# A change to a kernel

A Trainium2 kernel in raw Bass. Each change is traced through the code before it is run; then its result is given, and at the end why.

## The inputs

From the reference program:

~~~python
kernel_name = 'mk_conv_preact_d2_conv_nchw128_1a9ae1'
~~~

The reference program's inputs, by name, type and shape:

~~~text
x: float32 [16, 128, 64, 64]
L0_conv_g_pos: float32 [3, 128, 128, 3, 3]
L0_conv_g_neg: float32 [3, 128, 128, 3, 3]
L0_conv_bias: float32 [128]
L0_conv_input_factor: float32 []
L0_conv_output_factor: float32 []
L1_conv_Wq: float32 [64, 128]
L1_conv_Wk: float32 [64, 128]
L1_conv_Wv: float32 [64, 128]
L1_conv_B: float32 [64, 64]
L1_conv_Wm: float32 [128, 64]
~~~

## The kernel

This version passes the check below. Parts that the changes do not touch are left out, as marked.

~~~python
from contextlib import ExitStack
import concourse.bass as bass
from concourse import mybir
ALU = mybir.AluOpType
ACT = mybir.ActivationFunctionType
F32 = mybir.dt.float32
F16 = mybir.dt.float16
P = 128
B, H, W = 16, 64, 64
NP = 3
IC = 64
GROUP = 4
EPS = 1e-5
ROWS = 16
NG = H // ROWS
PX = ROWS * W
HALF = PX // 2
TP = ROWS // 2
PW = W + 2
STEPS = NG * NP
LAYER2 = 4
LEVELS = 127.0
C = 0.6 / LEVELS
ALPHA = 0.1 * C * C
KAPPA = 1023.0 / (LEVELS + ALPHA * LEVELS ** 3)
WSCALE = 64.0
STEP = 2.0 ** -8
ADC = C * 0.01 / STEP / (KAPPA * WSCALE)
CLIP = 16.0 / STEP
ROUND = 1.5 * 2.0 ** 23
ADC_SCALE = (2 * ADC, ADC, ADC)
ADC_ROUND = (2 * ROUND, ROUND, ROUND)
ADC_CLIP = (2 * CLIP, CLIP, CLIP)
def conv_layers_kernel(nc, x, g_pos, g_neg, bias, in_factor, out_factor, Wq, Wk, Wv, Bm, Wm, out):
# ... lines 35 to 39 left out
    with ctx:
        def sb(name, shape, dt=F32):
            return ctx.enter_context(nc.sbuf_tensor(name, shape, dt))
        def sem(name):
            return ctx.enter_context(nc.semaphore(name))
# ... lines 45 to 47 left out
        fl = sb("fl", [P, H + 2, PW], F16)
        T = [sb(f"T{i}", [P, 2, 4, H // 2, PW], F16) for i in range(2)]
        TH = [t[:, 0] for t in T]
        TL = [t[:, 1] for t in T]
        WH = sb("WH", [P, NP, 3, 4, P], F16)
        WL = sb("WL", [P, NP, 3, 4, P], F16)
        lv = [sb(f"lv{i}", [P, PX]) for i in range(2)]
        nn = sb("nn", [P, PX], F16)
        m2 = sb("m2", [P, HALF])
        u = [sb(f"u{i}", [P, ROWS, W]) for i in range(NP)]
        zf = sb("zf", [P, HALF])
        last_t = T[0][:, :, :, :, :].rearrange("p a b c d -> p (a b c d)")
        last_f = fh[:, :, :].rearrange("p r w -> p (r w)")
        def work(name, dt, size):
            own = sb(name, [P, size], dt)
            half_words = size * (2 if dt == F32 else 1)
            out = [own[:, :]]
            for k in range(1, NG):
                src, at = (last_f, free_f) if name in ("sa", "sb") else (last_t, free_t)
                piece = src[:, at[0]:at[0] + half_words]
                out.append(piece.bitcast(F32) if dt == F32 else piece)
                at[0] += half_words
            return out
# ... lines 71 to 78 left out
        def two(name, shape):
            return [sb(f"{name}{i}", shape) for i in range(2)]
# ... lines 81 to 98 left out
        mhalf = sb("mhalf", [P, 1])
        bcol = sb("bcol", [P, 1])
        inf = sb("inf", [P, 1])
        outf = sb("outf", [P, 1])
        fin = sb("fin", [P, 1])
        CK = P * 9
        gp = x1[:, 0, 0:NP * CK]
        gn = x1[:, 1, 0:NP * CK]
# ... lines 107 to 110 left out
        pairs = [ctx.enter_context(nc.psum_tensor(f"pair{i}", [P, 2, HALF], F32)) for i in range(3)]
        L = [ctx.enter_context(nc.psum_tensor(f"L{i}", [P, HALF], F32)) for i in range(2)]
        banks = [[t[:, :] for t in L]] + [[t[:, 0, :], t[:, 1, :]] for t in pairs]
        loaded = [sem(f"loaded{g}") for g in range(NG)]
        stored = [sem(f"stored{g}") for g in range(NG)]
        g_loaded = [sem(f"g_loaded{i}") for i in range(NP)]
        small_loaded = sem("small_loaded")
        factors_loaded = sem("factors_loaded")
        pads_zero = sem("pads_zero")
        consts_made = sem("consts_made")
        const_step = sem("const_step")
        w_diff = sem("w_diff")
        w_step = sem("w_step")
        w_turned = sem("w_turned")
        w_high = sem("w_high")
        w_done = sem("w_done")
        zeroed = sem("zeroed")
        b_exp = sem("b_exp")
# ... lines 129 to 145 left out
        squared = sem("squared")
        cubed = sem("cubed")
        f_ready = sem("f_ready")
        fh_ready = sem("fh_ready")
        fl_ready = sem("fl_ready")
        th_ready = sem("th_ready")
        tl_ready = sem("tl_ready")
        stats_in = [sem("stats_in0"), sem("stats_in1")]
        aggregated = [sem("aggregated0"), sem("aggregated1")]
        spread = [sem("spread0"), sem("spread1")]
        grouped = [sem("grouped0"), sem("grouped1")]
        gstats = [sem("gstats0"), sem("gstats1")]
        gmean = [sem("gmean0"), sem("gmean1")]
        gvar = [sem("gvar0"), sem("gvar1")]
# ... lines 160 to 179 left out
        second_done = sem("second_done")
        def waits_apart(eng, *waits):
            values = [v if isinstance(v, int) else eng.to_reg(v) for _, v in waits]
            eng.wait_ge(consts_made, 1)
            for (s, _), v in zip(waits, values):
                eng.wait_ge(s, v)
        def turn_bank(n):
            return pairs[n // 2][:, n % 2, :] if n < 6 else L[n % 2][:, :]
        def winograd_rows(eng, f, t, g):
            d = [f[:, g * ROWS + k:g * ROWS + k + ROWS - 1:2, :] for k in range(4)]
            rows = slice(g * TP, (g + 1) * TP)
            eng.tensor_tensor(t[:, 0, rows, :], d[0], d[2], ALU.subtract)
            eng.tensor_tensor(t[:, 1, rows, :], d[1], d[2], ALU.add)
            eng.tensor_tensor(t[:, 2, rows, :], d[2], d[1], ALU.subtract)
            return eng.tensor_tensor(t[:, 3, rows, :], d[3], d[1], ALU.subtract)
        block = ctx.enter_context(nc.Block())
        def nth(image, per_image, m, back=0):
            return image * per_image + (m + 1 - back * per_image)
        def phases(eng, phase):
            phase(0, 0, (False, False, True, True))
            phase(1, 1, (False, True, True, True))
            with eng.Fori(2, B - 3, 2) as p:
                phase(p, 0, (True, True, True, True))
                phase(p + 1, 1, (True, True, True, True))
            phase(B - 2, 0, (True, True, True, True))
            phase(B - 1, 1, (True, True, True, False))
            phase(B, 0, (True, True, False, False))
        @block.sync
        def _(sp):
            def load(image, parity, g):
                cols = slice(g * PX, (g + 1) * PX)
                sp.dma_start(xs[parity][:, cols].rearrange("p (a n) -> p a n", a=1),
                             x_v[:, bass.ds(image, 1), cols]).then_inc(loaded[g], 16)
            def store(image, parity, k):
                sp.wait_ge(second_done, nth(image, NG, k))
                cols = slice(k * PX, (k + 1) * PX)
                sp.dma_start(out_v[:, bass.ds(image, 1), cols],
                             x1[:, parity, cols].rearrange("p (a n) -> p a n", a=1)
                             ).then_inc(stored[k], 16)
            for g in range(NG):
                load(0, 0, g)
            sp.dma_start(inf[:, :], in_factor.partition_broadcast(P)).then_inc(factors_loaded, 16)
            sp.dma_start(bcol[:, :], bias.rearrange("(c a) -> c a", a=1)).then_inc(factors_loaded, 16)
            sp.dma_start(outf[:, :], out_factor.partition_broadcast(P)).then_inc(factors_loaded, 16)
            for i in range(NP):
                sp.dma_start(gp[:, i * CK:(i + 1) * CK], gp_v[:, i, :]).then_inc(g_loaded[i], 16)
                sp.dma_start(gn[:, i * CK:(i + 1) * CK], gn_v[:, i, :]).then_inc(g_loaded[i], 16)
            sp.dma_start(wqk_in[0:IC, :], Wq).then_inc(small_loaded, 16)
            sp.dma_start(wqk_in[IC:P, :], Wk).then_inc(small_loaded, 16)
            sp.dma_start(wv_in[0:IC, :], Wv).then_inc(small_loaded, 16)
            sp.wait_ge(zeroed, 1)
            sp.dma_start(bm_in[0:IC, 0:IC], Bm).then_inc(small_loaded, 16)
            sp.dma_start(bm_in[IC:P, IC:P], Bm).then_inc(small_loaded, 16)
            sp.dma_start(wm_in[:, 0:IC], Wm).then_inc(small_loaded, 16)
            sp.dma_start(wm_in[:, IC:P], Wm).then_inc(small_loaded, 16)
            for g in range(NG - 1):
                sp.wait_ge(stats_in[0], g + 1)
                load(1, 1, g)
            def phase(p, parity, images):
                prev2, prev, cur, nxt = images
                if nxt:
                    if prev:
                        sp.wait_ge(first_done, nth(p - 1, NG, NG - 1))
                    else:
                        sp.wait_ge(stats_in[0], NG)
                    load(p + 1, 1 - parity, NG - 1)
                for g in range(NG):
                    if nxt and g < NG - 1 and not (isinstance(p, int) and p + 2 >= B):
                        sp.wait_ge(first_done, nth(p, NG, g))
                        load(p + 2, parity, g)
                    if prev:
                        store(p - 1, 1 - parity, g)
            phases(sp, phase)
            for k in range(NG):
                sp.wait_ge(stored[k], 16 * B)
        @block.tensor
        def _(pe):
            def turn_plane(i):
                pe.wait_ge(w_step, 4 * (i + 1))
                if i == NP - 1:
                    pe.wait_ge(gvar[0], 1)
                for y in range(3):
                    n = i * 3 + y
                    if n == 8:
                        pe.wait_ge(w_done, 7)
                    d = gp[:, i * CK:(i + 1) * CK].rearrange("p (c y x) -> p y x c", y=3, x=3)
                    for j, src in enumerate((d[:, y, 0], ws[:, i, y, 0], ws[:, i, y, 1], d[:, y, 2])):
                        last = nc.tensor.transpose(turn_bank(n)[:, j * P:(j + 1) * P], src, ident[:, :])
                    last.then_inc(w_turned, 1)
            def turn_small():
                pe.wait_ge(small_loaded, 16 * 7)
                pe.wait_ge(w_done, 9)
                nc.tensor.transpose(L[0][:, 0:P], wqk_in, ident[:, :])
                nc.tensor.transpose(L[0][:, P:P + IC], wv_in[0:IC, :], ident[0:IC, 0:IC])
                nc.tensor.transpose(L[1][:, 0:P], bm_in, ident[:, :])
                nc.tensor.transpose(L[1][:, P:2 * P], wm_in, ident[:, :]).then_inc(small_turned, 1)
            def taps(out, plane, parity, g, j, fresh):
                rows = slice(g * TP, (g + 1) * TP)
                for y in range(3):
                    wh, wl = WH[:, plane, y, j, :], WL[:, plane, y, j, :]
                    th, tl = TH[parity][:, j, rows, y:y + W], TL[parity][:, j, rows, y:y + W]
                    nc.tensor.matmul(out, wh, th, start=fresh and y == 0, stop=False,
                                     skip_group_check=True)
                    nc.tensor.matmul(out, wh, tl, start=False, stop=False, skip_group_check=True)
                    last = nc.tensor.matmul(out, wl, th, start=False, stop=y == 2,
                                            skip_group_check=True)
                return last
            def middle(p, parity, n, j, first_image):
                g, i = divmod(n, NP)
                if j == 1:
                    if i == 0:
                        pe.wait_ge(th_ready, nth(p, NG, g))
                        pe.wait_ge(tl_ready, nth(p, NG, g))
                    if first_image and g == 0:
                        pe.wait_ge(w_done, 3 * (i + 1))
                    else:
                        pe.wait_ge(rounded, nth(p, STEPS, n - 3))
                last = taps(pairs[n % 3][:, j - 1, :], i, parity, g, j, True)
                if j == 2:
                    last.then_inc(mid_ready, 1)
            def outer(p, parity, n, j):
                g, i = divmod(n, NP)
                if j == 0:
                    pe.wait_ge(mid_mixed, nth(p, STEPS, n))
                last = taps(pairs[n % 3][:, j // 3, :], i, parity, g, j, False)
                if j == 3:
                    last.then_inc(conv_ready, 1)
            def group_stats(which, image):
                pe.wait_ge(spread[which], nth(image, 1, 0))
                nc.tensor.matmul(L[which][:, 0:GROUP + 1], gsum[:, :], gin[which][:, :],
                                 start=True, stop=True).then_inc(grouped[which], 1)
            def project(bank, cols, w):
                high, low = (t[:, cols * IC:(cols + 1) * IC] for t in wqkv)
                for m, (lhsT, rhs) in enumerate(((high, zh[w]), (low, zh[w]), (high, zl[w]))):
                    for h in range(2):
                        last = nc.tensor.matmul(bank[h * IC:(h + 1) * IC, :], lhsT,
                                                rhs[:, h * HALF:(h + 1) * HALF], start=m == 0,
                                                stop=m == 2, skip_group_check=True)
                return last
            def keys_values(image, k, w, nxt):
                pe.wait_ge(zh_ready, nth(image, NG, k))
                if isinstance(image, int) and image == B - 1 and k % 2 == 0:
                    pe.wait_ge(last_zl, k // 2 + 1)
                elif isinstance(image, int) and image == B - 1:
                    pe.wait_ge(zl_ready, nth(image, 2 * NG, k))
                else:
                    pe.wait_ge(zl_ready, nth(image, 2 * NG, 2 * k + 1))
                if k and not w:
                    pe.wait_ge(second_done, nth(image, NG, k - 1))
                if k == 0 and nxt:
                    pe.wait_ge(gvar[0], nth(image, 1, 0, -2))
                if w:
                    pe.wait_ge(rounded, STEPS * B)
                project(banks[w][0], 1, w)
                project(banks[w][1], 2, w).then_inc(kv_ready, 1)
            def numerator_denominator(image, k, w):
                pe.wait_ge(exp_ready, nth(image, NG, k))
                nc.tensor.matmul(banks[w][0], eb2[:, :], ek[w], start=True, stop=True)
                pe.wait_ge(ekv_ready, nth(image, NG, k))
                nc.tensor.matmul(banks[w][1], eb2[:, :], ekv[w], start=True, stop=True).then_inc(nd_ready, 1)
            def queries(image, k, w):
                pe.wait_ge(rec_ready, nth(image, NG, k))
                project(banks[w][0], 0, w).then_inc(q_ready, 1)
            def mix(image, k, w):
                pe.wait_ge(o_low, nth(image, NG, k))
                for h, src in ((0, sa[w]), (1, sbb[w])):
                    out = banks[w][1 - h]
                    nc.tensor.matmul(out, wmh[:, :], src, start=True, stop=False)
                    last = nc.tensor.matmul(out, wml[h][:, :], src, start=False, stop=True)
                last.then_inc(mix_ready, 1)
            def phase(p, parity, images):
                prev2, prev, cur, nxt = images
# ... lines 352 to 383 left out
                if not cur:
                    for stage in (lambda i, k, w: keys_values(i, k, w, False), numerator_denominator, queries, mix):
                        for k in range(NG):
                            stage(p - 1, k, k)
            pe.wait_ge(consts_made, 1)
            group_stats(0, 0)
            for i in range(NP - 1):
# ... lines 391 to 393 left out
        def _(act):
            def high_weights(i):
                for y in range(3):
                    n = 3 * i + y
                    act.wait_ge(w_turned, n + 1)
                    nc.scalar.activation(WH[:, i, y, :, :].rearrange("p j o -> p (j o)"), turn_bank(n),
                                         ACT.Identity, scale=WSCALE).then_inc(w_high, 1)
            def small_weights():
                act.wait_ge(small_turned, 1)
                nc.scalar.activation(wqkv[0][:, :], L[0][:, 0:3 * IC], ACT.Identity, scale=WSCALE)
                nc.scalar.activation(wmh[:, :], L[1][:, P:2 * P], ACT.Identity, scale=WSCALE).then_inc(small_high, 1)
                act.wait_ge(zeroed, 2)
                for h in range(2):
                    d = slice(h * IC, (h + 1) * IC)
                    nc.scalar.activation(eb2[d, d], L[1][d, d], ACT.Exp).then_inc(b_exp, 1)
            def level(image, parity, q):
                if q == 0:
                    act.wait_ge(scale_ready, nth(image, 1, 0))
                b = q % 2
                if not (isinstance(image, int) and image == 0 and q < 2):
                    act.wait_ge(fl_ready, nth(image, NG, q - 2))
                    act.wait_ge(fh_ready, nth(image, NG, q - 2))
                nc.scalar.activation(lv[b][:, :], xs[parity][:, q * PX:(q + 1) * PX], ACT.Identity,
                                     bias=bi1[:, :], scale=sc1[:, :]).then_inc(leveled, 1)
            def cubic(image, q):
                b = q % 2
                act.wait_ge(quantised, nth(image, NG, q))
                nc.scalar.activation(lv[b][:, :], nn[:, :], ACT.Square).then_inc(squared, 1)
                act.wait_ge(squared, nth(image, NG, q))
                nc.scalar.activation(lv[b][:, :], lv[b][:, :], ACT.Identity, bias=KAPPA,
                                     scale=KAPPA * ALPHA).then_inc(cubed, 1)
            def copy_m2(p, n, first_image):
                act.wait_ge(mid_ready, nth(p, STEPS, n))
                if not first_image or n >= 1:
                    act.wait_ge(mid_mixed, nth(p, STEPS, n - 1))
                nc.scalar.copy(m2[:, :], pairs[n % 3][:, 1, :]).then_inc(m2_copied, 1)
            def adc_round(p, n, first_image):
                i = n % NP
                act.wait_ge(conv_ready, nth(p, STEPS, n))
                if not first_image or n >= NP:
                    act.wait_ge(first_done, nth(p, NG, n // NP - 1))
                nc.scalar.activation(u[i][:, :, :].rearrange("p (t e) w -> p e t w", e=2),
                                     pairs[n % 3][:, :, :].rearrange("p e (t w) -> p e t w", w=W),
                                     ACT.Identity, bias=ADC_ROUND[i],
                                     scale=ADC_SCALE[i]).then_inc(rounded, 1)
                act.wait_ge(rounded, nth(p, STEPS, n))
                nc.scalar.activation(u[i][:, :, :], u[i][:, :, :], ACT.Relu,
                                     bias=ADC_CLIP[i] - ADC_ROUND[i]).then_inc(clipped_low, 1)
            def add_bias(p, parity, g):
                xg = xs[parity][:, g * PX:(g + 1) * PX]
                nc.scalar.activation(xg, xg, ACT.Identity, bias=bcol[:, :]).then_inc(biased, 1)
            def z_high(image, parity, k, w):
                if k == 0:
                    act.wait_ge(z_scale, nth(image, 1, 0))
                if not w:
                    act.wait_ge(q_ready, nth(image, NG, k - 1))
                nc.scalar.activation(zh[w], x1[:, parity, k * PX:(k + 1) * PX], ACT.Identity,
                                     bias=bi2[:, :], scale=rs[1][:, :]).then_inc(zh_ready, 1)
            def exponent(image, k, w):
                act.wait_ge(kv_ready, nth(image, NG, k))
                nc.scalar.activation(ek[w], banks[w][0], ACT.Exp, scale=1.0 / WSCALE).then_inc(exp_ready, 1)
            def gated_high(image, k, w):
                act.wait_ge(o_ready, nth(image, NG, k))
                nc.scalar.copy(sa[w][0:IC, :], rec[w][0:IC, :])
                nc.scalar.copy(sbb[w][IC:P, :], rec[w][IC:P, :]).then_inc(o_high, 1)
            def phase(p, parity, images):
                prev2, prev, cur, nxt = images
                first_image = isinstance(p, int) and p == 0
                for n in range(STEPS):
                    k, late = divmod(n - LAYER2, 2)
                    second = prev and cur and n >= LAYER2
                    if cur:
                        copy_m2(p, n, first_image)
                    if first_image and n == 0:
                        high_weights(NP - 1)
                    if first_image and n == 1:
                        small_weights()
                    if prev and cur and n in (3, 5, 7, 9):
                        z_high(p - 1, 1 - parity, (n - 3) // 2, 0)
                    if second:
                        gated_high(p - 1, k, 0) if late else exponent(p - 1, k, 0)
                    if cur and n % NP == 2:
# ... lines 476 to 488 left out
                if not cur and prev:
                    for k in range(NG):
                        z_high(p - 1, 1 - parity, k, k)
                    for stage in (exponent, gated_high):
                        for k in range(NG):
                            stage(p - 1, k, k)
            act.wait_ge(consts_made, 1)
            level(0, 0, 0)
            level(0, 0, 1)
            cubic(0, 0)
            high_weights(0)
            cubic(0, 1)
            high_weights(1)
            for q in range(2, NG):
                level(0, 0, q)
                cubic(0, q)
            phases(act, phase)
        @block.vector
        def _(dve):
            def sum_weights(i):
                dve.wait_ge(w_diff, i + 1)
                d = gp[:, i * CK:(i + 1) * CK].rearrange("p (c y x) -> p y x c", y=3, x=3)
                nc.vector.tensor_tensor(esum, d[:, :, 0, :], d[:, :, 2, :], ALU.add).then_inc(w_step, 1)
                dve.wait_ge(w_step, 4 * i + 1)
                nc.vector.tensor_scalar(esum, esum, 0.5, None, ALU.mult).then_inc(w_step, 1)
                dve.wait_ge(w_step, 4 * i + 2)
                for j in range(2):
                    nc.vector.scalar_tensor_tensor(out=ws[:, i, :, j, :], in0=d[:, :, 1, :], scalar=0.5 - j, in1=esum,
                                                   op0=ALU.mult, op1=ALU.add).then_inc(w_step, 1)
                dve.wait_ge(w_step, 4 * i + 4)
            def low_weights(i):
                for y in range(3):
                    n = 3 * i + y
                    dve.wait_ge(w_high, n + 1)
                    nc.vector.scalar_tensor_tensor(out=WL[:, i, y, :, :].rearrange("p j o -> p (j o)"),
                                                   in0=turn_bank(n), scalar=WSCALE,
                                                   in1=WH[:, i, y, :, :].rearrange("p j o -> p (j o)"),
                                                   op0=ALU.mult, op1=ALU.subtract).then_inc(w_done, 1)
            def small_low():
                dve.wait_ge(b_exp, 2)
                dve.wait_ge(small_high, 1)
                nc.vector.tensor_scalar(fin[:, :], outf[:, :], 2.0 * STEP, None, ALU.mult)
                nc.vector.scalar_tensor_tensor(out=wqkv[1][:, :], in0=L[0][:, 0:3 * IC], scalar=WSCALE,
                                               in1=wqkv[0][:, :], op0=ALU.mult, op1=ALU.subtract)
                dve.wait_ge(zeroed, 4)
                for h in range(2):
                    rows = slice(h * IC, (h + 1) * IC)
                    last = nc.vector.scalar_tensor_tensor(out=wml[h][rows, :], in0=L[1][rows, P:2 * P], scalar=WSCALE,
                                                          in1=wmh[rows, :], op0=ALU.mult, op1=ALU.subtract)
                last.then_inc(small_done, 1)
            def channel_stats(which, src, image, g):
                st = st12[which]
                for h in range(2):
                    c = 2 * g + h
                    last = nc.vector.bn_stats(st[:, c, :], src[:, c * HALF:(c + 1) * HALF])
                last.then_inc(stats_in[which], 1)
                if g == NG - 1:
                    waits_apart(dve, (stats_in[which], nth(image, NG, NG - 1)))
                    nc.vector.bn_aggr(mv[which][:, :], st[:, :, :].rearrange("p a b -> p (a b)")
                                      ).then_inc(aggregated[which], 1)
            def group_moments(which, image):
                dve.wait_ge(grouped[which], nth(image, 1, 0))
                nc.vector.bn_stats(gst[which][:, :], L[which][:, 0:GROUP]).then_inc(gstats[which], 1)
                waits_apart(dve, (gstats[which], nth(image, 1, 0)))
                nc.vector.bn_aggr(gmv[which][:, :], gst[which][:, :]).then_inc(gmean[which], 1)
                dve.wait_ge(gmean[which], nth(image, 1, 0))
                nc.vector.tensor_scalar(gv[which][:, :], L[which][:, GROUP:GROUP + 1], 1.0 / GROUP, gmv[which][:, 1:2],
                                        ALU.mult, ALU.add).then_inc(gvar[which], 1)
            def stats_x(image, parity, g):
                dve.wait_ge(loaded[g], nth(image, 16, 15))
                channel_stats(0, xs[parity], image, g)
            def quantise(image, q):
                b = q % 2
                dve.wait_ge(leveled, nth(image, NG, q))
                nc.vector.tensor_scalar(lv[b][:, :], lv[b][:, :], ROUND, ROUND - LEVELS, ALU.add, ALU.max
                                        ).then_inc(clip_lo, 1)
                dve.wait_ge(clip_lo, nth(image, NG, q))
                nc.vector.tensor_scalar(nn[:, :], lv[b][:, :], ROUND + LEVELS, ROUND, ALU.min, ALU.subtract
                                        ).then_inc(quantised, 1)
            def split_f(image, q):
                b = q % 2
                dve.wait_ge(cubed, nth(image, NG, q))
                nc.vector.tensor_tensor(lv[b][:, :], lv[b][:, :], nn[:, :], ALU.mult).then_inc(f_ready, 1)
                dve.wait_ge(f_ready, nth(image, NG, q))
                if q == 0 and not (isinstance(image, int) and image == 0):
                    dve.wait_ge(th_ready, nth(image, NG, NG - 1, 1))
                    dve.wait_ge(fl_ready, nth(image, NG, NG - 1, 1))
                rows = slice(1 + q * ROWS, 1 + (q + 1) * ROWS)
                nc.vector.tensor_scalar(fh[:, rows, 1:1 + W], lv[b][:, :].rearrange("p (r w) -> p r w", w=W),
                                        ROUND, ROUND, ALU.add, ALU.subtract).then_inc(fh_ready, 1)
            def rows_high(image, parity, g):
                dve.wait_ge(fh_ready, nth(image, NG, min(g + 1, NG - 1)))
                if not (isinstance(image, int) and image < 2):
                    dve.wait_ge(conv_ready, nth(image, STEPS, STEPS - 1, 2))
                winograd_rows(nc.vector, fh, TH[parity], g).then_inc(th_ready, 1)
            def mix_middle(p, n):
                pair, m = pairs[n % 3], m2
                dve.wait_ge(m2_copied, nth(p, STEPS, n))
                nc.vector.tensor_tensor(pair[:, 1, :], pair[:, 0, :], m[:, :], ALU.subtract)
                nc.vector.tensor_tensor(pair[:, 0, :], pair[:, 0, :], m[:, :], ALU.add).then_inc(mid_mixed, 1)
            def finish_group(p, parity, g):
                combine_planes(p, g)
                first_residual(p, parity, g)
            def combine_planes(p, g):
                uu = [t[:, :, :].rearrange("p r w -> p (r w)") for t in u]
                dve.wait_ge(clipped_low, nth(p, STEPS, NP * g + 2))
                nc.vector.tensor_scalar(uu[2], uu[2], 2 * ADC_CLIP[2], sum(ADC_CLIP), ALU.min, ALU.subtract
                                        ).then_inc(clipped, 1)
                dve.wait_ge(clipped, nth(p, NG, g))
                nc.vector.scalar_tensor_tensor(out=uu[1], in0=uu[1], scalar=2 * ADC_CLIP[1], in1=uu[2],
                                               op0=ALU.min, op1=ALU.add).then_inc(summed, 1)
            def first_residual(p, parity, g):
                uu = [t[:, :, :].rearrange("p r w -> p (r w)") for t in u]
                cols = slice(g * PX, (g + 1) * PX)
                dve.wait_ge(summed, nth(p, NG, g))
                nc.vector.scalar_tensor_tensor(out=uu[1], in0=uu[0], scalar=2 * ADC_CLIP[0], in1=uu[1],
                                               op0=ALU.min, op1=ALU.add).then_inc(combined, 1)
                dve.wait_ge(combined, nth(p, NG, g))
                dve.wait_ge(biased, nth(p, NG, g))
# ... lines 608 to 613 left out
            def stats_x1(p, parity, g):
                dve.wait_ge(first_done, nth(p, NG, g))
                channel_stats(1, x1[:, parity, :], p, g)
            def weighted_values(image, k, w):
                dve.wait_ge(exp_ready, nth(image, NG, k))
                nc.vector.scalar_tensor_tensor(out=ekv[w], in0=banks[w][1], scalar=1.0 / WSCALE, in1=ek[w],
                                               op0=ALU.mult, op1=ALU.mult).then_inc(ekv_ready, 1)
            def ratio(image, k, w):
                dve.wait_ge(nd_ready, nth(image, NG, k))
                nc.vector.reciprocal(rec[w], banks[w][0]).then_inc(rec_ready, 1)
                dve.wait_ge(rec_ready, nth(image, NG, k))
                nc.vector.tensor_tensor(rec[w], banks[w][1], rec[w], ALU.mult).then_inc(ratio_ready, 1)
            def gate(image, k, w):
                dve.wait_ge(q_ready, nth(image, NG, k))
                dve.wait_ge(ratio_ready, nth(image, NG, k))
                nc.vector.scalar_tensor_tensor(out=rec[w], in0=banks[w][0], scalar=1.0 / WSCALE, in1=rec[w],
                                               op0=ALU.mult, op1=ALU.mult).then_inc(o_ready, 1)
            def gated_low(image, k, w):
                dve.wait_ge(o_high, nth(image, NG, k))
                nc.vector.tensor_tensor(sa[w][IC:P, :], rec[w][0:IC, :], sa[w][0:IC, :], ALU.subtract)
                nc.vector.tensor_tensor(sbb[w][0:IC, :], rec[w][IC:P, :], sbb[w][IC:P, :], ALU.subtract
                                        ).then_inc(o_low, 1)
            def second_residual(image, parity, k, w):
                dve.wait_ge(mix_ready, nth(image, NG, k))
                for h in range(2):
                    xh = x1[:, parity, (2 * k + h) * HALF:(2 * k + h + 1) * HALF]
                    last = nc.vector.scalar_tensor_tensor(out=xh, in0=banks[w][1 - h], scalar=1.0 / WSCALE,
                                                          in1=xh, op0=ALU.mult, op1=ALU.add)
                last.then_inc(second_done, 1)
            def last_z_low(image, parity, k):
                dve.wait_ge(z_scale, nth(image, 1, 0))
                nc.vector.tensor_scalar(lv[k // 2][:, :], x1[:, parity, k * PX:(k + 1) * PX], rs[1][:, :], bi2[:, :],
                                        ALU.mult, ALU.add).then_inc(last_zf, 1)
                dve.wait_ge(last_zf, k // 2 + 1)
                dve.wait_ge(zh_ready, nth(image, NG, k))
                nc.vector.tensor_tensor(zl[k], lv[k // 2][:, :], zh[k], ALU.subtract).then_inc(last_zl, 1)
            def phase(p, parity, images):
                prev2, prev, cur, nxt = images
                p_is_first = isinstance(p, int) and p == 0
                for n in range(STEPS):
# ... lines 654 to 689 left out
                    if prev and n == 2:
                        group_moments(1, p - 1)
                    if nxt and n == 3:
                        group_moments(0, p + 1)
                    if p_is_first and n == 0:
                        low_weights(NP - 1)
                    if p_is_first and n == 1:
                        small_low()
                    if cur and n == 0:
                        split_f(p, 3)
                        rows_high(p, parity, 1)
                    if cur and n in (2, 3):
                        rows_high(p, parity, n)
# ... lines 703 to 725 left out
            for t in (fh, fl):
                for r in (0, H + 1):
                    nc.vector.memset(t[:, r, :], 0.0)
                for c in (0, W + 1):
                    last = nc.vector.memset(t[:, 1:H + 1, c:c + 1], 0.0)
                last.then_inc(pads_zero, 1)
            dve.wait_ge(const_step, 2)
            nc.vector.tensor_reduce(mask[:, :], ident[:, :].rearrange("p (b j) -> p j b", j=GROUP),
                                    mybir.AxisListType.X, ALU.add).then_inc(mask_made, 1)
            for g in range(NG):
                stats_x(0, 0, g)
            group_moments(0, 0)
            quantise(0, 0)
            sum_weights(0)
            split_f(0, 0)
            quantise(0, 1)
            low_weights(0)
            split_f(0, 1)
            sum_weights(1)
            rows_high(0, 0, 0)
            low_weights(1)
            sum_weights(2)
            quantise(0, 2)
            split_f(0, 2)
            quantise(0, 3)
            phases(dve, phase)
        @block.gpsimd
        def _(pool):
            c = const_step
            nc.gpsimd.memset(ident[:, :], 0.0).then_inc(c, 1)
            pool.wait_ge(c, 1)
            nc.gpsimd.affine_select(out=ident[:, :], in_=ident[:, :], compare_op=ALU.not_equal, fill=1.0,
                                    base=0, pattern=[[-1, P]], channel_multiplier=1).then_inc(c, 1)
            nc.gpsimd.memset(mhalf[:, :], -0.5)
            nc.gpsimd.memset(gsum[:, :], 1.0).then_inc(c, 1)
            gs = gsum[:, :].rearrange("p (b j) -> p b j", j=GROUP)
            pool.wait_ge(c, 3)
            nc.gpsimd.affine_select(out=gs, in_=gs, compare_op=ALU.is_ge, fill=0.0, base=0,
                                    pattern=[[-GROUP, P // GROUP], [0, GROUP]], channel_multiplier=1).then_inc(c, 1)
            pool.wait_ge(c, 4)
            nc.gpsimd.affine_select(out=gs, in_=gs, compare_op=ALU.is_ge, fill=0.0, base=GROUP - 1,
                                    pattern=[[GROUP, P // GROUP], [0, GROUP]], channel_multiplier=-1).then_inc(c, 1)
            pool.wait_ge(c, 5)
            pool.wait_ge(mask_made, 1)
            pool.wait_ge(factors_loaded, 16 * 3)
            nc.gpsimd.tensor_scalar(inf[:, :], inf[:, :], LEVELS, None, ALU.mult).then_inc(consts_made, 1)
            pool.wait_ge(consts_made, 1)
            def weight_difference(i):
                pool.wait_ge(g_loaded[i], 32)
                gi = gp[:, i * CK:(i + 1) * CK]
                nc.gpsimd.tensor_tensor(gi, gi, gn[:, i * CK:(i + 1) * CK], ALU.subtract).then_inc(w_diff, 1)
            def spread_stats(which, image):
                waits_apart(pool, (aggregated[which], nth(image, 1, 0)))
                nc.gpsimd.tensor_scalar(gin[which][:, 0:GROUP], mask[:, :], mv[which][:, 0:1], None, ALU.mult)
                nc.gpsimd.tensor_copy(gin[which][:, GROUP:GROUP + 1], mv[which][:, 1:2]).then_inc(spread[which], 1)
            def inverse_std(which, image):
                s = pool_step[which]
                waits_apart(pool, (gvar[which], nth(image, 1, 0)))
                nc.gpsimd.tensor_scalar(rs[which][:, :], gv[which][:, :], EPS, None, ALU.add).then_inc(s, 1)
                pool.wait_ge(s, nth(image, 2, 0))
                nc.gpsimd.tensor_tensor(rs[which][:, :], rs[which][:, :], mhalf[:, :], ALU.pow).then_inc(s, 1)
            def scale_x(image):
                inverse_std(0, image)
                pool.wait_ge(pool_step[0], nth(image, 2, 1))
                if not (isinstance(image, int) and image == 0):
                    pool.wait_ge(leveled, nth(image, NG, NG - 1, 1))
                nc.gpsimd.tensor_tensor(sc1[:, :], rs[0][:, :], inf[:, :], ALU.mult).then_inc(scale_made, 1)
                waits_apart(pool, (scale_made, nth(image, 1, 0)))
                nc.gpsimd.tensor_scalar(bi1[:, :], gmv[0][:, 0:1], sc1[:, :], -1.0, ALU.mult, ALU.mult
                                        ).then_inc(scale_ready, 1)
            def scale_z(image):
                inverse_std(1, image)
                waits_apart(pool, (pool_step[1], nth(image, 2, 1)))
                nc.gpsimd.tensor_scalar(bi2[:, :], gmv[1][:, 0:1], rs[1][:, :], -1.0, ALU.mult, ALU.mult
                                        ).then_inc(z_scale, 1)
            def z_low(image, parity, k, w):
                for h in range(2):
                    c = 2 * k + h
                    done = c if w == 0 else 2 * (k // 2) + h
                    if done == 0:
                        waits_apart(pool, (z_scale, nth(image, 1, 0)))
                    else:
                        waits_apart(pool, (zl_ready, nth(image, 2 * NG, done - 1)))
                    nc.gpsimd.tensor_scalar(zf[:, :], x1[:, parity, c * HALF:(c + 1) * HALF], rs[1][:, :],
                                            bi2[:, :], ALU.mult, ALU.add).then_inc(zf_ready, 1)
                    pool.wait_ge(zf_ready, nth(image, 2 * NG, done))
                    pool.wait_ge(zh_ready, nth(image, NG, k))
                    cols = slice(h * HALF, (h + 1) * HALF)
                    nc.gpsimd.tensor_tensor(zl[w][:, cols], zf[:, :], zh[w][:, cols], ALU.subtract
                                            ).then_inc(zl_ready, 1)
            def low_part(image, q):
                pool.wait_ge(fh_ready, nth(image, NG, q))
                rows = slice(1 + q * ROWS, 1 + (q + 1) * ROWS)
                if q == 0 and not (isinstance(image, int) and image == 0):
                    pool.wait_ge(tl_ready, nth(image, NG, NG - 1, 1))
                nc.gpsimd.tensor_tensor(fl[:, rows, 1:1 + W], lv[q % 2][:, :].rearrange("p (r w) -> p r w", w=W),
                                        fh[:, rows, 1:1 + W], ALU.subtract).then_inc(fl_ready, 1)
            def rows_low(image, parity, g):
                pool.wait_ge(fl_ready, nth(image, NG, min(g + 1, NG - 1)))
                if not (isinstance(image, int) and image < 2):
                    pool.wait_ge(conv_ready, nth(image, STEPS, STEPS - 1, 2))
                winograd_rows(nc.gpsimd, fl, TL[parity], g).then_inc(tl_ready, 1)
            def phase(p, parity, images):
                prev2, prev, cur, nxt = images
# ... lines 830 to 858 left out
                    rows_low(p + 1, 1 - parity, 1)
                if not cur:
                    for k in (1, 3):
                        z_low(p - 1, 1 - parity, k, k)
            spread_stats(0, 0)
            scale_x(0)
            weight_difference(0)
            weight_difference(1)
            pool.wait_ge(pads_zero, 2)
            low_part(0, 0)
            weight_difference(2)
            low_part(0, 1)
            rows_low(0, 0, 0)
            low_part(0, 2)
            rows_low(0, 0, 1)
            phases(pool, phase)
_INS = ["x", "L0_conv_g_pos", "L0_conv_g_neg", "L0_conv_bias", "L0_conv_input_factor", "L0_conv_output_factor",
        "L1_conv_Wq", "L1_conv_Wk", "L1_conv_Wv", "L1_conv_B", "L1_conv_Wm"]
_OUT = ((B, P, H, W), "float32")
def kernel(**inputs):
# ... lines 879 to 884 left out
    for name in _INS:
        a = _np.atleast_1d(_np.ascontiguousarray(inputs[name]))
        arrays[f"in_{name}_dram"] = a
        args.append(nc.dram_tensor(f"in_{name}_dram", a.shape, _mybir.dt.from_np(a.dtype), kind="ExternalInput").ap())
    shape, dtype = _OUT
    args.append(nc.dram_tensor("out_0_dram", shape, _mybir.dt.from_np(_np.dtype(dtype)), kind="ExternalOutput").ap())
# ... lines 891 to 894 left out
~~~

## The check

Each version is built for the chip and then run in the instruction-level simulator with its race detector on. The run must end, and the outputs must be finite and agree with the reference within bounds. A version can fail by a data race, a semaphore race, a deadlock, NaN or inf, wrong values, a read of memory that it has not written, or a refusal by the build. The simulator fills memory that was never written with NaN and refuses most reads of bytes that still belong to an earlier tile. The race detector takes semaphore waits and drains, with what follows from them, as order. Queue order serves between TensorE's matmuls and transposes, except in the row-tile case below; on another engine it does not order a compute instruction's write after an earlier compute instruction's read, whatever the distance. It also counts as data races, when nothing orders them, two engines on one PSUM bank and 32-partition quadrant, reads included; two matmuls from different row tiles of one tiling mode into one bank and quadrant; and two Pool instructions in which different Q7 cores both read or both write the same 16 partitions, the cores being counted from each operand's start partition. A wait on an engine's compute instruction covers its earlier compute instructions. Most reads of SBUF or PSUM bytes last written under another tensor's name are refused, padding included.

## Change 1, to the kernel above

~~~diff
--- before.py
+++ after.py
@@ -55,6 +55,7 @@
         nn = sb("nn", [P, PX], F16)
         m2 = sb("m2", [P, HALF])
         u = [sb(f"u{i}", [P, ROWS, W]) for i in range(NP)]
+        nn2 = u[0][:, :, :].rearrange("p r w -> p (r w)")[:, 0:PX // 2].bitcast(F16)
         zf = sb("zf", [P, HALF])
         last_t = T[0][:, :, :, :, :].rearrange("p a b c d -> p (a b c d)")
         last_f = fh[:, :, :].rearrange("p r w -> p (r w)")
@@ -118,7 +119,9 @@
         factors_loaded = sem("factors_loaded")
         pads_zero = sem("pads_zero")
         consts_made = sem("consts_made")
+        factor_scaled = sem("factor_scaled")
         const_step = sem("const_step")
+        w_diff0 = sem("w_diff0")
         w_diff = sem("w_diff")
         w_step = sem("w_step")
         w_turned = sem("w_turned")
@@ -150,6 +153,7 @@
         fl_ready = sem("fl_ready")
         th_ready = sem("th_ready")
         tl_ready = sem("tl_ready")
+        first_tl = sem("first_tl")
         stats_in = [sem("stats_in0"), sem("stats_in1")]
         aggregated = [sem("aggregated0"), sem("aggregated1")]
         spread = [sem("spread0"), sem("spread1")]
@@ -184,15 +188,17 @@
             for (s, _), v in zip(waits, values):
                 eng.wait_ge(s, v)
         def turn_bank(n):
-            return pairs[n // 2][:, n % 2, :] if n < 6 else L[n % 2][:, :]
-        def winograd_rows(eng, f, t, g):
+            return L[n - 6][:, :] if n in (6, 7) else pairs[min(n, 5) // 2][:, min(n, 5) % 2, :]
+        def winograd_rows(eng, f, t, g, which=range(4)):
             d = [f[:, g * ROWS + k:g * ROWS + k + ROWS - 1:2, :] for k in range(4)]
             rows = slice(g * TP, (g + 1) * TP)
-            eng.tensor_tensor(t[:, 0, rows, :], d[0], d[2], ALU.subtract)
-            eng.tensor_tensor(t[:, 1, rows, :], d[1], d[2], ALU.add)
-            eng.tensor_tensor(t[:, 2, rows, :], d[2], d[1], ALU.subtract)
-            return eng.tensor_tensor(t[:, 3, rows, :], d[3], d[1], ALU.subtract)
+            for k in which:
+                a, b, op = ((0, 2, ALU.subtract), (1, 2, ALU.add), (2, 1, ALU.subtract), (3, 1, ALU.subtract))[k]
+                last = eng.tensor_tensor(t[:, k, rows, :], d[a], d[b], op)
+            return last
         block = ctx.enter_context(nc.Block())
+        def integers(image, q):
+            return nn2 if isinstance(image, int) and image == 0 and q == 1 else nn[:, :]
         def nth(image, per_image, m, back=0):
             return image * per_image + (m + 1 - back * per_image)
         def phases(eng, phase):
@@ -216,11 +222,12 @@
                 sp.dma_start(out_v[:, bass.ds(image, 1), cols],
                              x1[:, parity, cols].rearrange("p (a n) -> p a n", a=1)
                              ).then_inc(stored[k], 16)
-            for g in range(NG):
-                load(0, 0, g)
+            load(0, 0, 0)
             sp.dma_start(inf[:, :], in_factor.partition_broadcast(P)).then_inc(factors_loaded, 16)
             sp.dma_start(bcol[:, :], bias.rearrange("(c a) -> c a", a=1)).then_inc(factors_loaded, 16)
             sp.dma_start(outf[:, :], out_factor.partition_broadcast(P)).then_inc(factors_loaded, 16)
+            for g in range(1, NG):
+                load(0, 0, g)
             for i in range(NP):
                 sp.dma_start(gp[:, i * CK:(i + 1) * CK], gp_v[:, i, :]).then_inc(g_loaded[i], 16)
                 sp.dma_start(gn[:, i * CK:(i + 1) * CK], gn_v[:, i, :]).then_inc(g_loaded[i], 16)
@@ -261,7 +268,7 @@
                 for y in range(3):
                     n = i * 3 + y
                     if n == 8:
-                        pe.wait_ge(w_done, 7)
+                        pe.wait_ge(w_done, 6)
                     d = gp[:, i * CK:(i + 1) * CK].rearrange("p (c y x) -> p y x c", y=3, x=3)
                     for j, src in enumerate((d[:, y, 0], ws[:, i, y, 0], ws[:, i, y, 1], d[:, y, 2])):
                         last = nc.tensor.transpose(turn_bank(n)[:, j * P:(j + 1) * P], src, ident[:, :])
@@ -289,7 +296,10 @@
                 if j == 1:
                     if i == 0:
                         pe.wait_ge(th_ready, nth(p, NG, g))
-                        pe.wait_ge(tl_ready, nth(p, NG, g))
+                        if first_image and g == 0:
+                            pe.wait_ge(first_tl, 1)
+                        else:
+                            pe.wait_ge(tl_ready, nth(p, NG, g))
                     if first_image and g == 0:
                         pe.wait_ge(w_done, 3 * (i + 1))
                     else:
@@ -300,6 +310,8 @@
             def outer(p, parity, n, j):
                 g, i = divmod(n, NP)
                 if j == 0:
+                    if isinstance(p, int) and p == 0 and n == 0:
+                        pe.wait_ge(tl_ready, 1)
                     pe.wait_ge(mid_mixed, nth(p, STEPS, n))
                 last = taps(pairs[n % 3][:, j // 3, :], i, parity, g, j, False)
                 if j == 3:
@@ -418,7 +430,7 @@
             def cubic(image, q):
                 b = q % 2
                 act.wait_ge(quantised, nth(image, NG, q))
-                nc.scalar.activation(lv[b][:, :], nn[:, :], ACT.Square).then_inc(squared, 1)
+                nc.scalar.activation(lv[b][:, :], integers(image, q), ACT.Square).then_inc(squared, 1)
                 act.wait_ge(squared, nth(image, NG, q))
                 nc.scalar.activation(lv[b][:, :], lv[b][:, :], ACT.Identity, bias=KAPPA,
                                      scale=KAPPA * ALPHA).then_inc(cubed, 1)
@@ -466,6 +478,7 @@
                         copy_m2(p, n, first_image)
                     if first_image and n == 0:
                         high_weights(NP - 1)
+                        cubic(0, 3)
                     if first_image and n == 1:
                         small_weights()
                     if prev and cur and n in (3, 5, 7, 9):
@@ -492,6 +505,8 @@
                     for stage in (exponent, gated_high):
                         for k in range(NG):
                             stage(p - 1, k, k)
+            act.wait_ge(factors_loaded, 16 * 3)
+            nc.scalar.activation(inf[:, :], inf[:, :], ACT.Identity, scale=LEVELS).then_inc(factor_scaled, 1)
             act.wait_ge(consts_made, 1)
             level(0, 0, 0)
             level(0, 0, 1)
@@ -499,14 +514,17 @@
             high_weights(0)
             cubic(0, 1)
             high_weights(1)
-            for q in range(2, NG):
-                level(0, 0, q)
-                cubic(0, q)
+            level(0, 0, 2)
+            cubic(0, 2)
+            level(0, 0, 3)
             phases(act, phase)
         @block.vector
         def _(dve):
             def sum_weights(i):
-                dve.wait_ge(w_diff, i + 1)
+                if i:
+                    dve.wait_ge(w_diff, i)
+                else:
+                    dve.wait_ge(w_diff0, 1)
                 d = gp[:, i * CK:(i + 1) * CK].rearrange("p (c y x) -> p y x c", y=3, x=3)
                 nc.vector.tensor_tensor(esum, d[:, :, 0, :], d[:, :, 2, :], ALU.add).then_inc(w_step, 1)
                 dve.wait_ge(w_step, 4 * i + 1)
@@ -563,12 +581,12 @@
                 nc.vector.tensor_scalar(lv[b][:, :], lv[b][:, :], ROUND, ROUND - LEVELS, ALU.add, ALU.max
                                         ).then_inc(clip_lo, 1)
                 dve.wait_ge(clip_lo, nth(image, NG, q))
-                nc.vector.tensor_scalar(nn[:, :], lv[b][:, :], ROUND + LEVELS, ROUND, ALU.min, ALU.subtract
+                nc.vector.tensor_scalar(integers(image, q), lv[b][:, :], ROUND + LEVELS, ROUND, ALU.min, ALU.subtract
                                         ).then_inc(quantised, 1)
             def split_f(image, q):
                 b = q % 2
                 dve.wait_ge(cubed, nth(image, NG, q))
-                nc.vector.tensor_tensor(lv[b][:, :], lv[b][:, :], nn[:, :], ALU.mult).then_inc(f_ready, 1)
+                nc.vector.tensor_tensor(lv[b][:, :], lv[b][:, :], integers(image, q), ALU.mult).then_inc(f_ready, 1)
                 dve.wait_ge(f_ready, nth(image, NG, q))
                 if q == 0 and not (isinstance(image, int) and image == 0):
                     dve.wait_ge(th_ready, nth(image, NG, NG - 1, 1))
@@ -693,6 +711,8 @@
                         group_moments(0, p + 1)
                     if p_is_first and n == 0:
                         low_weights(NP - 1)
+                        split_f(0, 2)
+                        quantise(0, 3)
                     if p_is_first and n == 1:
                         small_low()
                     if cur and n == 0:
@@ -735,19 +755,21 @@
             for g in range(NG):
                 stats_x(0, 0, g)
             group_moments(0, 0)
+            dve.wait_ge(g_loaded[0], 32)
+            nc.vector.tensor_tensor(gp[:, 0:CK], gp[:, 0:CK], gn[:, 0:CK], ALU.subtract).then_inc(w_diff0, 1)
+            sum_weights(0)
             quantise(0, 0)
-            sum_weights(0)
-            split_f(0, 0)
             quantise(0, 1)
             low_weights(0)
+            split_f(0, 0)
+            sum_weights(1)
             split_f(0, 1)
-            sum_weights(1)
             rows_high(0, 0, 0)
+            dve.wait_ge(fl_ready, 2)
+            winograd_rows(nc.vector, fl, TL[0], 0, (1, 2)).then_inc(first_tl, 1)
             low_weights(1)
             sum_weights(2)
             quantise(0, 2)
-            split_f(0, 2)
-            quantise(0, 3)
             phases(dve, phase)
         @block.gpsimd
         def _(pool):
@@ -756,7 +778,6 @@
             pool.wait_ge(c, 1)
             nc.gpsimd.affine_select(out=ident[:, :], in_=ident[:, :], compare_op=ALU.not_equal, fill=1.0,
                                     base=0, pattern=[[-1, P]], channel_multiplier=1).then_inc(c, 1)
-            nc.gpsimd.memset(mhalf[:, :], -0.5)
             nc.gpsimd.memset(gsum[:, :], 1.0).then_inc(c, 1)
             gs = gsum[:, :].rearrange("p (b j) -> p b j", j=GROUP)
             pool.wait_ge(c, 3)
@@ -766,10 +787,9 @@
             nc.gpsimd.affine_select(out=gs, in_=gs, compare_op=ALU.is_ge, fill=0.0, base=GROUP - 1,
                                     pattern=[[GROUP, P // GROUP], [0, GROUP]], channel_multiplier=-1).then_inc(c, 1)
             pool.wait_ge(c, 5)
+            nc.gpsimd.memset(mhalf[:, :], -0.5).then_inc(consts_made, 1)
+            pool.wait_ge(consts_made, 1)
             pool.wait_ge(mask_made, 1)
-            pool.wait_ge(factors_loaded, 16 * 3)
-            nc.gpsimd.tensor_scalar(inf[:, :], inf[:, :], LEVELS, None, ALU.mult).then_inc(consts_made, 1)
-            pool.wait_ge(consts_made, 1)
             def weight_difference(i):
                 pool.wait_ge(g_loaded[i], 32)
                 gi = gp[:, i * CK:(i + 1) * CK]
@@ -789,6 +809,8 @@
                 pool.wait_ge(pool_step[0], nth(image, 2, 1))
                 if not (isinstance(image, int) and image == 0):
                     pool.wait_ge(leveled, nth(image, NG, NG - 1, 1))
+                else:
+                    pool.wait_ge(factor_scaled, 1)
                 nc.gpsimd.tensor_tensor(sc1[:, :], rs[0][:, :], inf[:, :], ALU.mult).then_inc(scale_made, 1)
                 waits_apart(pool, (scale_made, nth(image, 1, 0)))
                 nc.gpsimd.tensor_scalar(bi1[:, :], gmv[0][:, 0:1], sc1[:, :], -1.0, ALU.mult, ALU.mult
@@ -862,13 +884,12 @@
                         z_low(p - 1, 1 - parity, k, k)
             spread_stats(0, 0)
             scale_x(0)
-            weight_difference(0)
             weight_difference(1)
             pool.wait_ge(pads_zero, 2)
             low_part(0, 0)
+            low_part(0, 1)
             weight_difference(2)
-            low_part(0, 1)
-            rows_low(0, 0, 0)
+            winograd_rows(nc.gpsimd, fl, TL[0], 0, (0, 3)).then_inc(tl_ready, 1)
             low_part(0, 2)
             rows_low(0, 0, 1)
             phases(pool, phase)
~~~

### Trace

1. The hunks, in order.
- `nn2` is an F16 view of the first PX//2 words of `u[0]`.
- New semaphores are `factor_scaled`, `w_diff0` and `first_tl`.
- `turn_bank(8)` moves from `L[0]` to `pairs[2][:, 1, :]`, and its wait becomes `w_done` 6.
- `winograd_rows` gains `which`; `integers` picks `nn2` for image 0, q 1.
- SP moves the factor loads ahead of x loads 1 to 3.
- PE waits `first_tl` for the first middle and `tl_ready` 1 for the first outer.
- ACT scales `inf`, ends its prologue at `level(0, 0, 3)`, and runs `cubic(0, 3)` in phase 0, n 0.
- DVE takes weight difference 0, reorders its prologue, and writes TL[0] planes 1 and 2 of group 0.
- Pool moves the `mhalf` memset and puts `consts_made` on it, drops the `inf` scaling, reorders `low_part`, and calls `winograd_rows` directly for planes 0 and 3.

2. Can `nn2` be overwritten or read early? PX//2 = 512 words of four bytes hold 1024 F16 values, all written by `quantise(0, 1)` under u0's own name. The readers are `cubic(0, 1)`, which waits `quantised` 2, and `split_f(0, 1)`, which waits `cubed` 2. The next writer is `adc_round(0, 0)`, after `conv_ready` 1. That needs `th_ready` 1, which `rows_high(0, 0, 0)` gives after DVE's own wait on `f_ready` 2. ACT's own read is covered by its `squared` 2 wait. The line `dve.wait_ge(f_ready, nth(image, NG, q))` closes this.

3. `nn` itself: q 0 writes it, and q 2 writes it after `split_f(0, 0)`, whose `f_ready` 1 wait precedes. `quantise(0, 3)` follows `split_f(0, 2)`, which waits `f_ready` 3. ACT's squares are covered by `cubed`. The order 0, 1, 2, 3 of the `quantised` and `leveled` increments is kept.

4. Is bank `pairs[2][:, 1, :]` free for n = 8? Its earlier content is n = 5. `w_done` 6 means that DVE finished reading n = 5, and DVE had itself waited `w_high` 6, so ACT is finished too. The next writer is `middle` at n = 2, which waits `w_done` 9. No n = 0 or n = 1 tap touches pairs[2]. The transposes clear written-bits there, but `middle` starts with `start=True`. `turn_small` waits `w_done` 9 before L. The bank move is ordered.

5. Does the new `consts_made` lose an order? It no longer implies `factors_loaded`. ACT waits `act.wait_ge(factors_loaded, 16 * 3)`, all three loads, before `inf` and later `bcol`. DVE reads `outf` in `small_low` only after `b_exp` 2 and `small_high` 1, which follow ACT's wait. Pool reads `inf` after `factor_scaled` 1. `ident` and `gsum` precede the memset, and `pool.wait_ge(c, 5)` precedes it as well. `mask` is read by Pool after `pool.wait_ge(mask_made, 1)`. `const_step` still counts five.

6. Weight differences: DVE waits `g_loaded[0]` 32 and then `w_diff0` 1. Pool's differences 1 and 2 raise `w_diff` to 1 and 2, which matches `dve.wait_ge(w_diff, i)` for i = 1 and 2. The gn bytes in `x1[:, 1]` are overwritten much later by DVE, after its own `w_diff0` wait. Both inputs start at partition 0, in SBUF, so the operation is legal.

7. Deadlock by hand. DVE `low_weights(0)` needs `w_high` 3; ACT gets there after `cubic(0, 0)`, which needs `quantised` 1, already given. `split_f(0, 1)` needs `cubed` 2, and `cubic(0, 1)` needs `quantised` 2, given before `low_weights(0)`. `dve.wait_ge(fl_ready, 2)` needs Pool's `low_part(0, 1)`, which needs `fh_ready` 2, already given. `sum_weights(2)` needs `w_diff` 2, which depends on nothing later. ACT's `level(0, 0, 2)` needs `fl_ready` 1 and `cubic(0, 2)` needs `quantised` 3. In phase 0, `low_weights(2)` needs `w_high` 9, then `split_f(0, 2)` needs `cubed` 3, and `quantise(0, 3)` needs `leveled` 4, so `cubic(0, 3)` follows `high_weights(2)`. The place of `turn_plane(2)` and of `mix_middle` in phase is left out; the printed chains contain no cycle.

8. Do the TL consumers match their producers? Middles use j = 1 and 2, written by DVE with `first_tl`. Outers use j = 0 and 3, written by Pool with `tl_ready` 1. Later counts are unchanged: `rows_low(0, 0, 1)` gives `tl_ready` 2. DVE reads fl rows 0 to 17 after `fl_ready` 2; the pads are covered because Pool had waited `pads_zero`. Pool's later overwrite of `fl` for image 1 waits `fh_ready` 5, which follows DVE's read.

9. Is Pool's own read of `fl` ordered after its writes? The old call was `rows_low(0, 0, 0)`, whose first line is `pool.wait_ge(fl_ready, nth(image, NG, min(g + 1, NG - 1)))`, that is `fl_ready` 2. The new sequence is `low_part(0, 0)`, `low_part(0, 1)`, `weight_difference(2)`, `winograd_rows(nc.gpsimd, fl, TL[0], 0, (0, 3))`. `winograd_rows` contains no wait.

10. The bytes are concrete. `low_part(0, 0)` writes fl rows 1 to 16 and `low_part(0, 1)` writes rows 17 to 32. Plane 0 reads `d[0]`, rows 0, 2 to 14, and `d[2]`, rows 2, 4 to 16. Plane 3 reads `d[3]`, rows 3, 5 to 17, and `d[1]`, rows 1, 3 to 15. Row 17 is the second write's, and the rest is the first's.

11. Could another wait cover them? Between the last write and the read Pool waits only `g_loaded[2]` 32, which SP's loads raise without regard to Pool. Before `low_part(0, 1)` Pool waits `fh_ready` 2, given by `split_f(0, 1)`. DVE has by then waited on nothing that follows `low_part(0, 0)`: its `fl_ready` 2 wait comes after `rows_high(0, 0, 0)`, and ACT's `level(0, 0, 2)` comes after `high_weights(1)`. So neither write has a completion wait before the read.

12. Could queue order serve? All operands start at partition 0, so each Q7 core reads only its own partitions, and the Trainium skill's GPSIMD Engine Reference warns about partitions that a different core wrote. On silicon each core would go through its share in order. The check, however, takes semaphore waits and drains as order, and between compute instructions grants queue order only on TensorE, the row-tile case apart. The kernel itself waits for such same-engine reads: `pool.wait_ge(zf_ready, ...)` before `zf` is read, and the `fl_ready` wait in `rows_low`. The one instruction in between, `weight_difference(2)`, carries no wait on `fl_ready`.

13. Weighing. Aliases, banks, weight counts, factors and the DVE/Pool split of TL all close. The Pool read of `fl` rows 1 to 17, after `low_part(0, 0)` and `low_part(0, 1)` with no `fl_ready` wait, remains open and lies on every schedule in the prologue. The values would probably be right, so the forecast is a report of unordered accesses to `fl`. The doubt is whether the detector lets Pool queue order serve a read after a write with one instruction between.

Verdict before the run: it fails with a data race (chance of passing: 24 in 100).

### Result

The version failed with a data race.

~~~text
RaceCondition: Single-core race (core 0)
READ(fl) without proper synchronization with prior op WRITE(fl) which is Pool instruction #19, but this READ is only synchronized with Pool instructions through #18.
Prior Instruction I-6753 :  PL TensorTensor wait:S[fh_ready]>=1 out=[dt.float16@fl_set+67:[[4356, 128], [66, 16], [1, 64]]] in=[dt.float32@lv0_set:[[1024, 128], [1, 1024]], dt.float16@fh_set+67:[[4356, 128], [66, 16], [1, 64]]] op=AluOpType.subtract  update:S[fl_ready]++1
Current Instruction I-6758 :  PL TensorTensor out=[dt.float16@T0_set+8448:[[16896, 128], [1, 528]]] in=[dt.float16@fl_set:[[4356, 128], [132, 8], [1, 66]], dt.float16@fl_set+132:[[4356, 128], [132, 8], [1, 66]]] op=AluOpType.subtract 
~~~

## Trying a fix

Steps 9 to 13 found this fault. The READ, I-6758, writes plane 0 at `T0_set+8448`. Pool instruction #19, I-6753, is `low_part(0, 0)`, writing at `fl_set+67`; the READ is ordered only through #18. Pool needs `fl_ready` 2 immediately before its direct `winograd_rows`, covering both `fl` writes.

~~~diff
--- before.py
+++ after.py
@@ -890,4 +890,5 @@
             low_part(0, 1)
             weight_difference(2)
+            pool.wait_ge(fl_ready, 2)
             winograd_rows(nc.gpsimd, fl, TL[0], 0, (0, 3)).then_inc(tl_ready, 1)
             low_part(0, 2)
~~~

`low_part(0, 0)` and `low_part(0, 1)` raise `fl_ready` to 2 before the added wait, so both Pool reads of `fl` rows 0 to 17 are ordered after the writes, and no count changes. Both increments come from earlier Pool work, so no cycle arises. The DVE counterpart already waits for 2. The remaining risk is a second fault hidden by this one, in the shortened prologue or in the left-out phase lines; the printed chains show none. Chance of passing: 88 in 100.

The patched version passed the check.

The pass confirms that with the wait no race on `fl` is left and that no second fault showed in this check; the patched version was not run on a chip. The patch cures the fault. It gives up only the freedom for the direct `winograd_rows` to start before `low_part(0, 1)` has completed; DVE's share of TL stays. The wait need not stand immediately before the call, as the try put it: between `low_part(0, 1)` and `weight_difference(2)` it would order the same reads after the same writes. The hunks of the change passed together, so none is proven alone.

## Why change 1 failed

The check's rule decides: semaphore waits and drains order Pool instructions, and queue order does not, here for a read after a write. Before the change the `fl_ready` 2 wait at the head of `rows_low(0, 0, 0)` protected these reads. Chip harm is unclear: all operands start at partition 0, and the Trainium skill's GPSIMD Engine Reference gives its stale-read warning for a different core's partitions.

The trace in hindsight. Steps 9 to 11 decided it: the wait lost with `rows_low`, the rows, and the absence of a covering wait.

Step 8 is false in "DVE reads fl rows 0 to 17". Planes 1 and 2 use only `d[1]` (rows 1 to 15) and `d[2]` (rows 2 to 16), so DVE reads rows 1 to 16; the finding does not depend on it. Step 10 is false in "the rest is the first's": row 0, which plane 0 reads through `d[0]`, and the pad columns 0 and 65 come from DVE's memsets, which Pool's `pads_zero` wait covers; this too leaves the finding as it is.

Step 6's later overwrite of gn by DVE rested on the partly left-out `first_residual`, and step 7 left `phase` open.

The failure settles step 13's doubt: Pool queue order did not serve this read after write. The patched version's pass bears out, for the simulator and for the hunks together, the aliases, banks and waits that closed in steps 2 to 8.

To carry over. When a helper that begins with a wait is replaced by a direct call to its body, check that every earlier access that the wait ordered before the body's reads and writes is still ordered by a semaphore wait or a drain, with what follows from them. Under this check that includes the engine's own earlier accesses, except where TensorE's queue order serves.
